# A change to a kernel

A Trainium2 kernel in raw Bass. Each change is traced through the code before it is run; then its result is given, and at the end why.

## The inputs

From the reference program:

~~~python
kernel_name = 'mk_sandwich_d1_jaxref_r4_b61a87'
_drawn_inputs = setup_inputs
def setup_inputs(seed: int=0):
    np.random.seed(seed)
    _w = jnp.asarray
    def _L0_attn_setup():
        import jax, jax.numpy as jnp
        import numpy as np
        N_IN = 256
        KSIZE = 31
        PAD_L = 30
        HEADS = 16
        key = jax.random.key(seed)
        k1, k2 = jax.random.split(key)
        B, T, C = (2, 512, N_IN)
        x = jax.random.normal(k1, (B, T, C), dtype=jnp.float32)
        w_lin = jax.random.normal(k2, (HEADS * KSIZE, C), dtype=jnp.float32) * (1.0 / np.sqrt(C))
        return {'x': x, 'w_lin': w_lin}
    _L0_attn_in = _L0_attn_setup()
    def _L0_ffn_setup():
        import jax, jax.numpy as jnp
        import numpy as np
        HIDDEN = 256
        MOE_FF = 128
        SHARED_FF = 704
        NUM_EXPERTS = 16
        TOP_K = 2
        NORM_TOPK = True
        key = jax.random.key(seed)
        ks = jax.random.split(key, 8)
        s = 0.02
        return {'layer_input': jax.random.normal(ks[0], (1, 512, HIDDEN), dtype=jnp.float32), 'gate_w': jax.random.normal(ks[1], (NUM_EXPERTS, HIDDEN), dtype=jnp.float32) * s, 'w_gate_up': jax.random.normal(ks[2], (NUM_EXPERTS, HIDDEN, 2 * MOE_FF), dtype=jnp.float32) * s, 'w_down': jax.random.normal(ks[3], (NUM_EXPERTS, MOE_FF, HIDDEN), dtype=jnp.float32) * s, 'shared_w_gate': jax.random.normal(ks[4], (SHARED_FF, HIDDEN), dtype=jnp.float32) * s, 'shared_w_up': jax.random.normal(ks[5], (SHARED_FF, HIDDEN), dtype=jnp.float32) * s, 'shared_w_down': jax.random.normal(ks[6], (HIDDEN, SHARED_FF), dtype=jnp.float32) * s, 'shared_gate_w': jax.random.normal(ks[7], (1, HIDDEN), dtype=jnp.float32) * s}
    _L0_ffn_in = _L0_ffn_setup()
    _d = {'L0_attn_x': _L0_attn_in['x'], 'L0_attn_w_lin': _L0_attn_in['w_lin'], 'L0_ffn_gate_w': _L0_ffn_in['gate_w'], 'L0_ffn_w_gate_up': _L0_ffn_in['w_gate_up'], 'L0_ffn_w_down': _L0_ffn_in['w_down'], 'L0_ffn_shared_w_gate': _L0_ffn_in['shared_w_gate'], 'L0_ffn_shared_w_up': _L0_ffn_in['shared_w_up'], 'L0_ffn_shared_w_down': _L0_ffn_in['shared_w_down'], 'L0_ffn_shared_gate_w': _L0_ffn_in['shared_gate_w']}
    _x0 = _d['L0_attn_x']
    _d['L0_attn_x'] = jax.random.normal(jax.random.fold_in(jax.random.key(seed), 1), (4, 2048, 256), dtype=_x0.dtype)
    del _x0
    return _d
def setup_inputs(seed=0):
    import zlib
    import numpy as np
    out = dict(_drawn_inputs(seed))
    spreads = {}
    factors = {}
    for name, (base, spread) in spreads.items():
        noise = np.random.default_rng([zlib.crc32(name.encode()), seed]).standard_normal(out[name].shape)
        drawn = base * np.exp(spread * noise) if base else spread * noise
        out[name] = jnp.asarray(drawn.astype(out[name].dtype))
    for name, factor in factors.items():
        out[name] = (out[name] * factor).astype(out[name].dtype)
    return out
~~~

## The kernel

This version passes the check below. Parts that the changes do not touch are left out, as marked.

~~~python
from contextlib import ExitStack
import concourse.bass as bass
from concourse import mybir
F32 = mybir.dt.float32
F32R = mybir.dt.float32r
U32 = mybir.dt.uint32
I32 = mybir.dt.int32
ALU = mybir.AluOpType
ACT = mybir.ActivationFunctionType
AX = mybir.AxisListType
P = 128
BATCH, SEQ, C = 4, 2048, 256
T = BATCH * SEQ
HEADS, KS, HC = 16, 31, 16
CC = C // P
J = 32
# ... lines 17 to 24 left out
NT = T // P
FF, E, MF = 704, 16, 128
FT = 6
FL = FF - (FT - 1) * P
GW = 18
TOPK = 2
NBLK = T * TOPK // P + E - 1
# ... lines 32 to 37 stand in the diff
    eng.sem_inc(passed, 1)
def build_program(nc, x, wd, gw, wsh, wdn, we, out):
    first_d = nc.dram_tensor("first_stores", [32, P, 4], F32).ap()
    xn_d = nc.dram_tensor("xn_scratch", [BATCH, NBB + 1, J, C], F32).ap()
    yn_d = nc.dram_tensor("yn_scratch", [NT, P, C], F32).ap()
# ... lines 43 to 50 stand in the diff
        ident = sb("ident", [P, P])
        ones = sb("ones", [P, P])
        neg_half = sb("neg_half", [P, 4])
# ... lines 54 to 62 stand in the diff
        attention(nc, x, wd, gw, xn_d, yn_d, ynt_d, x2_d, ident, ones, neg_half, eps, logits, top, pb)
        sems = {n: ctx.enter_context(nc.semaphore("sh_" + n)) for n in Shared.SEMS}
        yt = sb("yt", [P, 2, 4, CC, P])
# ... lines 66 to 79 stand in the diff
        self.nc, self.logits, self.s_step, self.steps = nc, logits, s_step, 0
        self.iota = sb("iota_i", [P, E], I32)
        self.rev = sb("rev", [P, E])
        self.best = sb("best", [P, TOPK, NT])
        self.which = sb("which", [P, TOPK, NT])
    def done(self, ve, ins):
        self.steps += 1
        ins.then_inc(self.s_step, 1)
        ve.wait_ge(self.s_step, self.steps)
# ... lines 89 to 91 left out
    def find(self, ve, lo, hi, pick, rest):
        v, n = self.nc.vector, hi - lo
        lg = self.logits[:, lo:hi, 0:E]
        rv = self.rev[:, None, :].to_broadcast([P, n, E])
        for k in range(TOPK):
            src = lg if k == 0 else rest[:]
            best, which = self.best[:, k, lo:hi], self.which[:, k, lo:hi]
            self.done(ve, v.tensor_reduce(best, src, AX.X, ALU.max))
            self.done(ve, v.tensor_tensor(pick[:], src, self.over_experts(best, n), ALU.is_equal))
            self.done(ve, v.tensor_tensor(pick[:], pick[:], rv, ALU.mult))
            self.done(ve, v.tensor_reduce(which, pick[:], AX.X, ALU.max))
            if k == 0:
                self.done(ve, v.tensor_tensor(pick[:], rv, self.over_experts(which, n), ALU.is_equal))
                self.done(ve, v.scalar_tensor_tensor(rest[:], pick[:], -3e38, lg, ALU.mult, ALU.add))
def skewed(eng, count, *work):
    lead, lag = max(0, *(o for o, _ in work)), max(0, *(-o for o, _ in work))
    def step(i, q):
        for offset, f in work:
            if not isinstance(i, int) or 0 <= i + offset < count:
                f(i + offset, (q + offset) % 2)
    U = 4 if count - lead - lag >= 8 else 2
    turns = (count - lead - lag) // U
    for i in range(-lead, lag):
        step(i, i % 2)
    with eng.Fori(0, turns) as k:
        for u in range(U):
            step(k * U + (lag + u), (lag + u) % 2)
    for i in range(lag + U * turns, count + lag):
        step(i, i % 2)
def attention(nc, x, wd, gw, xn_d, yn_d, ynt_d, x2_d, ident, ones, neg_half, eps, logits, top, pb):
# ... lines 122 to 124 left out
    with ExitStack() as ctx:
        def sb(name, shape, dt=F32):
            return ctx.enter_context(nc.sbuf_tensor(name, shape, dt))
        def sem(name):
            return ctx.enter_context(nc.semaphore(name))
# ... lines 130 to 168 left out
        block = ctx.enter_context(nc.Block())
# ... lines 170 to 195 left out
        def _(sp):
# ... lines 197 to 249 left out
        def _(po):
# ... lines 251 to 256 left out
            nc.gpsimd.affine_select(out=ident[:], in_=ident[:], compare_op=ALU.not_equal, fill=1.0, base=0,
                                    pattern=[[-1, P]], channel_multiplier=1).then_inc(s["ident_ok"], 1)
            def places(i):
# ... lines 260 to 269 left out
                if 3 <= i < 3 + HS:
                    k = i - 3
                    part = slice(32 * k, 32 * k + 32)
                    po.wait_ge(s["norm_ok"], i + 4)
                    nc.gpsimd.memset(xbd[part, :, :, SLOT_C + k:SLOT_C + k + 1, :], 1.0).then_inc(s["places_ok"], 1)
                    nc.gpsimd.affine_select(out=mask[part, 0], in_=mask[part, 0], compare_op=ALU.is_ge, fill=0.0, base=-2,
                                            pattern=[[-1, J]], channel_multiplier=1).then_inc(s["places_ok"], 1)
                    nc.gpsimd.affine_select(out=mask[part, 1], in_=mask[part, 1], compare_op=ALU.is_ge, fill=0.0, base=0,
                                            pattern=[[1, J]], channel_multiplier=-1).then_inc(s["places_ok"], 1)
                    po.wait_ge(s["places_ok"], 5 + 4 * k)
                    nc.gpsimd.affine_select(out=mask[part, 1], in_=mask[part, 1], compare_op=ALU.is_ge, fill=0.0, base=J - 2,
                                            pattern=[[-1, J]], channel_multiplier=1).then_inc(s["places_ok"], 1)
# ... lines 282 to 410 left out
        def _(act):
# ... lines 412 to 489 left out
        def _(pe):
# ... lines 491 to 563 left out
                at(h, i, taps)
            def product_step(h, i):
                at(h, i - 6, router)
                at(h, i, lambda n: products(n, 0))
# ... lines 568 to 574 stand in the diff
        def sem(name):
            return ctx.enter_context(nc.semaphore(name))
        NBK = NBLK + 1
        rev, best = top.rev, top.best
        pick = sb("pick", [P, NT - top.EARLY, E])
        rest = sb("rest", [P, NT - top.EARLY, E])
        hot = sb("hot", [P, TOPK, NT, E])
        below = sb("below", [P, P])
        below_r = sb("below_r", [P, P], F32R)
# ... lines 584 to 589 stand in the diff
        den = sb("den", [P, NT])
        zs = sb("zs", [P, NT])
        cs = sb("cs", [P, E, NT])
        ones_l = sb("ones_l", [P, E, NT])
# ... lines 594 to 598 left out
        base = sb("base", [P, E])
# ... lines 600 to 602 left out
        passed = sb("passed_b", [P, NBT, E])
# ... lines 604 to 607 left out
        last = sb("last", [1, E])
        s_clear = sem("r_clear")
# ... lines 610 to 616 left out
        s_iota, s_below, s_gap, s_exp, s_hot, s_sums = (
            sem(n) for n in "r_iota r_below r_gap r_exp r_hot r_sums".split())
        block = ctx.enter_context(nc.Block())
        def clear(eng, which):
            eng.wait_ge(s_clear, 2)
            rows = xg_d.rearrange("(b p) c -> b p c", p=P)
# ... lines 623 to 629 stand in the diff
            sp.dma_start(graw[:], wsh).then_inc(s_w_in, 16)
            sp.dma_start(draw[:], wdn).then_inc(s_w_in, 16)
            for n in range(2):
                load_turned(sp, sems, yt, ynt_d, n, n)
            clear(sp, range(E // 2))
        @block.gpsimd
# ... lines 636 to 641 stand in the diff
            nc.gpsimd.affine_select(out=below[:], in_=below[:], compare_op=ALU.is_gt, fill=0.0, base=0,
                                    pattern=[[1, P]], channel_multiplier=-1).then_inc(s_below, 1)
            po.wait_ge(s_split, 2)
            nc.gpsimd.tensor_tensor(gl[:], graw[:], gh[:].bitcast(F32), ALU.subtract)
            nc.gpsimd.tensor_tensor(dl[:], draw[:], dh[:].bitcast(F32), ALU.subtract)
        @block.scalar
        def _(act):
            act.preload_act_table(ACT.Exp)
            nc.scalar.activation(ones_r[:], ones[:], ACT.Copy)
            act.wait_ge(s_below, 2)
            nc.scalar.activation(below_r[:], below[:], ACT.Copy).then_inc(s_below, 1)
            act.wait_ge(s_gap, 1)
            nc.scalar.activation(gap[:], gap[:], ACT.Exp).then_inc(s_exp, 1)
            nc.scalar.activation(zs[:], logits[:, :, E], ACT.Exp, scale=-1.0).then_inc(s_exp, 1)
            act.wait_ge(s_w_in, 32)
            nc.scalar.activation(gh[:], graw[:], ACT.Copy).then_inc(s_split, 1)
            nc.scalar.activation(dh[:], draw[:], ACT.Copy).then_inc(s_split, 1)
            clear(act, range(E // 2, E + 1))
        @block.tensor
        def _(pe):
            pe.wait_ge(s_below, 3)
            pe.wait_ge(s_hot, 1)
            hb = both[:].rearrange("p t e -> p (t e)")
            for k in range(2):
                nc.tensor.matmul(pb[k][:], below_r[:], hb[:, 512 * k:512 * k + 512], start=True, stop=True).then_inc(s_sums, 1)
            for k in range(2):
                nc.tensor.matmul(pb[2 + k][:], ones_r[:], hb[:, 512 * k:512 * k + 512], start=True, stop=True).then_inc(s_sums, 1)
            pe.wait_ge(s_turn, 1)
            for k in range(NBT):
                ins = nc.tensor.matmul(pb[4][0:1, k * P:(k + 1) * P], bcol[:, k:k + 1], ident[:], start=True, stop=True)
            ins.then_inc(s_turn, 1)
        @block.vector
        def _(ve):
# ... lines 675 to 682 stand in the diff
                done(v.tensor_tensor(hot[:, k], rev[:, None, :].to_broadcast([P, NT, E]),
                                     top.over_experts(top.which[:, k], NT), ALU.is_equal))
            v.tensor_tensor(both[:], hot[:, 0], hot[:, 1], ALU.add).then_inc(s_hot, 1)
# ... lines 686 to 697 stand in the diff
                                   pb[2 + k][:].rearrange("p (t e) -> p e t", e=E)))
            done(v.tensor_tensor_scan(upto[:].rearrange("p e t -> p (e t)"), ones_l[:].rearrange("p e t -> p (e t)"),
                                      cs[:].rearrange("p e t -> p (e t)"), 0.0, ALU.mult, ALU.add))
# ... lines 701 to 714 left out
            v.tensor_copy(clear_i[:], clear_f[:]).then_inc(s_clear, 1)
# ... lines 716 to 736 left out
SHARED_CHUNKS = T // 512 // 2
# ... lines 738 to 741 left out
class Shared:
    SEMS = "yt_in0 yt_in1 yh_ok yl_ok gu_full sg_ok hf_ok hh_ok hl_ok dn_full so_ok".split()
    def __init__(self, ctx, nc, name, sems, base, split, yt, ynt_d, shgate, so, pb):
        def sb(n, shape, dt=F32):
            return ctx.enter_context(nc.sbuf_tensor(name + n, shape, dt))
        self.nc, self.base, self.ynt_d, self.shgate, self.so, self.pb = nc, base, ynt_d, shgate, so, pb
        self.gh, self.gl, self.dh, self.dl = split
        self.yt = yt
        self.yh = sb("yh", [P, 2, CC, 512], F32R)
        self.yl = sb("yl", [P, 2, CC, 512], F32R)
        self.sg = sb("sg", [P, 2, 512])
# ... lines 753 to 766 left out
    def load_yt(self, sp, i, q):
# ... lines 768 to 796 left out
        up = self.pb[2 * k + 1][:] if m < FT - 1 else self.pb[2 * k][FL:2 * FL, :]
# ... lines 798 to 828 left out
    def products(self, pe):
        def chunk(i, q, first=False, last=False):
# ... lines 831 to 833 left out
            for m in range(FT):
                if m + 2 < FT:
                    self.gate_up(pe, i, q, m + 2)
                elif not last:
# ... lines 838 to 851 stand in the diff
        block = ctx.enter_context(nc.Block())
        @block.sync
# ... lines 854 to 865 stand in the diff
                    sp.dma_start(eraw[:, k:k + 1], we[bass.ds(i * EPC + k, 1)].rearrange("e p w -> p e w")
                                 ).then_inc(s[f"e_in{k}"], 16)
            def store(i, q):
# ... lines 869 to 892 stand in the diff
            def chunk(i, q, first=False, last=False):
                if first:
                    sh.split_high(act, i, q)
                for m in range(FT):
                    sh.silu(act, i, q, m)
                    if m == 1 and not first:
                        act.wait_ge(s["so_out"], (i - 1) * 16 + 16)
                        sh.leave(act, i - 1, 1 - q)
                    if m == 2 and not last:
                        sh.split_high(act, i + 1, 1 - q)
                    if m in (3, 4):
                        act.wait_ge(s[f"e_in{m - 3}"], i * 16 + 16)
                        nc.scalar.activation(eh[:, bass.ds(i * EPC + m - 3, 1)], eraw[:, m - 3:m - 2], ACT.Copy).then_inc(s["e_hi"], 1)
                if last:
                    act.wait_ge(s["so_out"], i * 16 + 16)
                    sh.leave(act, i, q)
            sh.chunks(act, chunk)
        @block.vector
        def _(ve):
            sh.credits(ve)
            ve.sem_inc(s["e_lo"], EPC)
# ... lines 914 to 923 stand in the diff
                        sh.split_low(ve, i + 1, 1 - q)
                    if m in (4, 5):
                        e = i * EPC + m - 4
                        ve.wait_ge(s["e_hi"], e + 1)
                        nc.vector.tensor_tensor(el[:, bass.ds(e, 1)], eraw[:, m - 4:m - 3], eh[:, bass.ds(e, 1)].bitcast(F32),
                                                ALU.subtract).then_inc(s["e_lo"], 1)
# ... lines 930 to 934 left out
                chunk(k * 2 + 3, 1)
            chunk(SHARED_CHUNKS - 2, 0)
            chunk(SHARED_CHUNKS - 1, 1, last=True)
# ... lines 938 to 944 stand in the diff
            return ctx.enter_context(nc.sbuf_tensor(name, shape, dt))
# ... lines 946 to 952 stand in the diff
        hm = sb("ehm", [P, 2, P])
# ... lines 954 to 967 stand in the diff
                step(n, n % R)
            with eng.Fori(0, (TO - FROM) // R) as i:
                if enter:
                    enter(i * R + FROM, FROM % R)
                for u in range(R):
                    step(i * R + FROM + u, (FROM + u) % R)
            if enter:
# ... lines 975 to 980 stand in the diff
                    f(n + ahead, (r + ahead) % R)
# ... lines 982 to 1003 stand in the diff
            def turn_x(b, r):
                pe.wait_ge(xg_in[r], (b - r) * (16 // R) + 16)
                for c in range(CC):
                    ins = nc.tensor.transpose(px[r % 2][:, c * P:(c + 1) * P], xg[:, r, c * P:(c + 1) * P], ident[:])
                ins.then_inc(s["x_full"], 1)
# ... lines 1009 to 1015 left out
            def find(_, r):
                if words:
                    w, shift = words.pop(0)
                    held[r] = (w >> shift) & (E - 1)
# ... lines 1020 to 1023 left out
            def gate_up(b, r):
# ... lines 1025 to 1032 left out
                ins.then_inc(s["gu_full"], 1)
            def turn_h(b, r):
                pe.wait_ge(s["hm_ok"], b + 3)
                nc.tensor.transpose(ph[r % 2][:, 0:P], hm[:, r % 2], ident[:]).then_inc(s["ht_full"], 1)
            def down(b, r):
                e = held[r]
                pe.wait_ge(s["hl_ok"], b + 3)
                pe.wait_ge(s["yo_ok"], b + 1)
# ... lines 1041 to 1043 left out
                ins.then_inc(s["y_full"], 1)
            load_words(0)
            steps(pe, lambda n, r: parts(n, r, (2, turn_x), (1, gate_up), (0, turn_h), (-1, down), (2, find)), enter)
        @block.scalar
        def _(act):
            act.preload_act_table(ACT.Silu)
# ... lines 1050 to 1055 stand in the diff
            def h_high(b, r):
                act.wait_ge(s["ht_full"], b + 1)
                nc.scalar.activation(hh[:, r % 2], ph[r % 2][:, 0:P], ACT.Copy).then_inc(s["hh_ok"], 1)
            steps(act, lambda n, r: parts(n, r, (2, x_high), (1, silu), (0, h_high)))
        @block.vector
        def _(ve):
            for name in ("xl_ok", "hm_ok", "hl_ok", "yo_ok"):
                ve.sem_inc(s[name], 2)
            def x_low(b, r):
                ve.wait_ge(s["xh_ok"], b + 1)
# ... lines 1066 to 1081 stand in the diff
        def sb(name, shape, dt=F32):
            return ctx.enter_context(nc.sbuf_tensor(name, shape, dt))
        so = sb("cso", [P, G, C])
        kept = sb("ckept", [P, G, C])
        y = sb("cy", [P, 2, G, TOPK, C])
# ... lines 1087 to 1100 stand in the diff
        def first_tile(v, i):
            return i * G + v * (NT // 2)
        @block.sync
        def _(sp):
            for v in range(2):
                sp.dma_start(first_d[8 + v], ones[:, 0:4]).then_inc(s[f"o_out{v}"], 16)
            def load_yt(i, q):
                sh.load_yt(sp, i, q)
            def load_x2(v):
                def f(i, q):
                    sp.wait_ge(s[f"o_ok{v}"], i * G + G)
# ... lines 1112 to 1117 stand in the diff
                sp.dma_start(kept[:], sh_d[bass.ds(i * G, G)].rearrange("t p c -> p t c")).then_inc(s["kept_in"], 16)
            def store(v):
                def f(i, q):
                    sp.wait_ge(s[f"o_ok{v}"], i * G + 2 * G)
# ... lines 1122 to 1141 stand in the diff
                    nc.gpsimd.tensor_tensor(rstd[:, v, k:k + 2], mv[:, v, k:k + 2, 1], eps[:, 0:2], ALU.add).then_inc(s[f"var_ok{v}"], 1)
                nc.gpsimd.tensor_tensor(shift[:, v], zero[:], mv[:, v, :, 0], ALU.subtract).then_inc(s[f"var_ok{v}"], 1)
                po.wait_ge(s[f"var_ok{v}"], i * 3 + 3)
                for k in range(0, G, 2):
# ... lines 1146 to 1158 stand in the diff
        def _(act):
            act.preload_act_table(ACT.Silu)
            def centred(v, i):
                act.wait_ge(s[f"norm_ok{v}"], i + 1)
                for k in range(G):
                    nc.scalar.activation(ff[:, v, k], ff[:, v, k], ACT.Identity, scale=rstd[:, v, k:k + 1],
                                         bias=shift[:, v, k:k + 1]).then_inc(s[f"z_ok{v}"], 1)
# ... lines 1166 to 1180 left out
                    sh.leave(act, i, q)
                    centred(1, i)
            sh.chunks(act, chunk)
        @block.vector
# ... lines 1185 to 1211 stand in the diff
                    nc.vector.bn_aggr(mv[:, v, k], st[:, v, k]).then_inc(s[f"mv_ok{v}"], 1)
            def finish(v, i):
                ve.wait_ge(s[f"x2_in{v}"], i * 16 + 16)
                ve.wait_ge(s[f"o_out{v}"], i * 16 + 16)
                for k in range(G):
                    ve.wait_ge(s[f"z_ok{v}"], i * G + k + 1)
# ... lines 1218 to 1225 stand in the diff
                    if m == 0 and not first and not (isinstance(i, int) and i < 2):
                        finish(1, i - 2)
                    if m == 1 and not first:
# ... lines 1229 to 1235 stand in the diff
                        sh.split_low(ve, i + 1, 1 - q)
                    if m == 4:
# ... lines 1238 to 1245 stand in the diff
                    finish(0, i)
                    sums(1, i, range(G))
                    finish(1, i)
            chunk(0, 0, first=True)
# ... lines 1250 to 1256 left out
        def _(pe):
            sh.products(pe)
def _layouts(i):
    import numpy as np
    taps = i["L0_attn_w_lin"].reshape(HEADS, KS, C)
    ring = np.concatenate([taps, taps[:, KS - 1:]], 1)[:, [(k - 1) % J for k in range(2 * J)]]
    ring = ring.reshape(HEADS, 2 * J, HS, NG, HC).swapaxes(3, 4).reshape(HEADS, 2 * J, C)
# ... lines 1264 to 1266 left out
    gate, up = i["L0_ffn_shared_w_gate"], i["L0_ffn_shared_w_up"]
    rows = [a[m * P:(m + 1) * P] for m in range(FT) for a in (gate, up)]
    wsh = np.concatenate(rows, 0).T.reshape(CC, P, 2 * FF).transpose(1, 0, 2)
    dn = np.concatenate([i["L0_ffn_shared_w_down"].T, np.zeros((FT * P - FF, C), "f")], 0)
    wdn = dn.reshape(FT, P, C).transpose(1, 0, 2)
    gu = i["L0_ffn_w_gate_up"].reshape(E, CC, P, 2 * MF).transpose(0, 2, 1, 3).reshape(E, P, CC * 2 * MF)
    we = np.concatenate([gu, i["L0_ffn_w_down"]], 2)
# ... lines 1274 to 1286 left out
~~~

## The check

Each version is built for the chip and then run in the instruction-level simulator with its race detector on. The run must end, and the outputs must be finite and agree with the reference within bounds. A version can fail by a data race, a semaphore race, a deadlock, NaN or inf, wrong values, a read of memory that it has not written, or a refusal by the build. The simulator fills memory that was never written with NaN and refuses most reads of bytes that still belong to an earlier tile. The race detector takes semaphore waits and drains, with what follows from them, as order. Queue order serves between TensorE's matmuls and transposes, except in the row-tile case below; on another engine it does not order a compute instruction's write after an earlier compute instruction's read, whatever the distance. It also counts as data races, when nothing orders them, two engines on one PSUM bank and 32-partition quadrant, reads included; two matmuls from different row tiles of one tiling mode into one bank and quadrant; and two Pool instructions in which different Q7 cores both read or both write the same 16 partitions, the cores being counted from each operand's start partition. A wait on an engine's compute instruction covers its earlier compute instructions. Most reads of SBUF or PSUM bytes last written under another tensor's name are refused, padding included.

## Change 1, to the kernel above

~~~diff
--- before.py
+++ after.py
@@ -32,6 +32,7 @@
 SLOTS = (NBLK + 1) * P
 SPARE = NBLK + 1 + E
 PACK, PACK_BITS = 5, 4
+ROW = C + 2
 EPS = 1e-5
 def wait_apart(eng, passed, sem, value):
     eng.wait_ge(sem, value)
@@ -43,8 +44,8 @@
     ynt_d = nc.dram_tensor("ynt_scratch", [NT, P, CC, P], F32).ap()
     x2_d = nc.dram_tensor("x2_scratch", [NT, P, C], F32).ap()
     sh_d = nc.dram_tensor("shared_scratch", [NT // 2, P, C], F32).ap()
-    xg_d = nc.dram_tensor("sorted_rows", [(SPARE + E) * P, C], F32).ap()
-    yg_d = nc.dram_tensor("expert_rows", [SLOTS, C], F32).ap()
+    xg_d = nc.dram_tensor("sorted_rows", [(SPARE + E) * P, ROW], F32).ap()
+    y_d = nc.dram_tensor("expert_rows", [TOPK * T, C], F32).ap()
     with ExitStack() as ctx:
         def sb(name, shape, dt=F32):
             return ctx.enter_context(nc.sbuf_tensor(name, shape, dt))
@@ -54,9 +55,9 @@
         eps = sb("eps", [P, 4])
         logits = sb("logits", [P, NT, GW])
         slots = sb("slots", [P, NT, TOPK], U32)
-        share = sb("share", [P, NT, TOPK])
+        tag = sb("tag", [P, NT, TOPK, 2])
         shgate = sb("shgate", [P, NT])
-        no_row = sb("no_row", [P, C])
+        no_row = sb("no_row", [P, ROW])
         block_expert = sb("block_expert", [1, NBLK + 1 + PACK], I32)
         pb = [ctx.enter_context(nc.psum_tensor(f"bank{i}", [P, 512], F32)) for i in range(8)]
         top = TopTwo(nc, logits, sb, ctx.enter_context(nc.semaphore("top_step")))
@@ -66,14 +67,14 @@
         cleared = ctx.enter_context(nc.semaphore("cleared"))
         split = [sb(name, shape, F32R) for name, shape in
                  (("gh", [P, CC, 2 * FF]), ("gl", [P, CC, 2 * FF]), ("dh", [P, FT, C]), ("dl", [P, FT, C]))]
-        routing(nc, logits, slots, share, shgate, block_expert, no_row, xg_d, cleared, sems, yt, ynt_d, ident, ones,
+        routing(nc, logits, slots, tag, shgate, block_expert, no_row, xg_d, cleared, sems, yt, ynt_d, ident, ones,
                 wsh, wdn, split, top, pb)
         with ExitStack() as inner:
             eh = inner.enter_context(nc.sbuf_tensor("eh", [P, E, 3 * C], F32R))
             el = inner.enter_context(nc.sbuf_tensor("el", [P, E, 3 * C], F32R))
-            shared_and_scatter(nc, sems, we, split, eh, el, yt, ynt_d, yn_d, xg_d, first_d, slots, shgate, sh_d, cleared, pb)
-            experts(nc, sems, eh, el, yt, ynt_d, first_d, xg_d, yg_d, ident, ones, block_expert, pb)
-        shared_and_combine(nc, sems, split, yt, first_d, ynt_d, x2_d, yg_d, sh_d, ones, neg_half, eps, slots, share, shgate, out, pb)
+            shared_and_scatter(nc, sems, we, split, eh, el, yt, ynt_d, yn_d, xg_d, first_d, slots, tag, shgate, sh_d, cleared, pb)
+            experts(nc, sems, eh, el, yt, ynt_d, first_d, xg_d, y_d, ident, ones, block_expert, pb)
+        shared_and_combine(nc, sems, split, yt, first_d, ynt_d, x2_d, y_d, sh_d, ones, neg_half, eps, shgate, out, pb)
 class TopTwo:
     EARLY = NT - 8
     def __init__(self, nc, logits, sb, s_step):
@@ -568,7 +569,7 @@
                 at(h, i - 5, turn_yn)
                 at(h, i, lambda n: products(n, 1))
             flow(taps_step, product_step)
-def routing(nc, logits, slots, share, shgate, block_expert, no_row, xg_d, cleared, sems, yt, ynt_d, ident, ones, wsh, wdn, split, top, pb):
+def routing(nc, logits, slots, tag, shgate, block_expert, no_row, xg_d, cleared, sems, yt, ynt_d, ident, ones, wsh, wdn, split, top, pb):
     with ExitStack() as ctx:
         def sb(name, shape, dt=F32):
             return ctx.enter_context(nc.sbuf_tensor(name, shape, dt))
@@ -584,6 +585,8 @@
         ones_r = sb("ones_r", [P, P], F32R)
         NBT = -(-NBK // P)
         blk_i = sb("blk_i", [P, NBT], I32)
+        row_i = sb("row_i", [P, NT, TOPK], I32)
+        beyond = sb("beyond", [P, 1], I32)
         blk = sb("blk", [P, NBT])
         both = sb("both", [P, NT, E], F32R)
         gap = sb("gap", [P, NT])
@@ -623,7 +626,7 @@
             for e in which:
                 b = eng.value_load(clear_i[0:1, e:e + 1], min_val=0, max_val=SPARE + E - 1 if e < E else SPARE - E)
                 n = 1 if e < E else E
-                eng.dma_start(rows[bass.ds(b, n)].rearrange("b p c -> p b c"), no_row[:, None, :].to_broadcast([P, n, C])
+                eng.dma_start(rows[bass.ds(b, n)].rearrange("b p c -> p b c"), no_row[:, None, :].to_broadcast([P, n, ROW])
                               ).then_inc(cleared, 16)
         @block.sync
         def _(sp):
@@ -636,6 +639,8 @@
         def _(po):
             nc.gpsimd.memset(no_row[:], 0.0).then_inc(s_clear, 1)
             nc.gpsimd.iota(blk_i[:], pattern=[[P, NBT]], base=0, channel_multiplier=1).then_inc(s_iota, 1)
+            nc.gpsimd.iota(row_i[:], pattern=[[TOPK * P, NT], [1, TOPK]], base=0, channel_multiplier=TOPK).then_inc(s_iota, 1)
+            nc.gpsimd.iota(beyond[:], pattern=[[0, 1]], base=TOPK * T, channel_multiplier=0).then_inc(s_iota, 1)
             nc.gpsimd.memset(below[:], 1.0).then_inc(s_below, 1)
             nc.gpsimd.memset(ones_l[:], 1.0).then_inc(s_iota, 1)
             po.wait_ge(s_below, 1)
@@ -675,8 +680,11 @@
             def done(ins):
                 top.done(ve, ins)
             v = nc.vector
-            ve.wait_ge(s_iota, 1)
+            ve.wait_ge(s_iota, 3)
+            ve.wait_ge(s_clear, 1)
             done(v.tensor_copy(blk[:], blk_i[:]))
+            done(v.tensor_copy(tag[:, :, :, 0], row_i[:]))
+            done(v.tensor_copy(no_row[:, C:C + 1], beyond[:]))
             done(v.memset(bexp[:, NBK:], 0.0))
             top.find(ve, top.EARLY, NT, pick, rest)
             for k in range(TOPK):
@@ -686,12 +694,12 @@
             v.tensor_tensor(gap[:], best[:, 1], best[:, 0], ALU.subtract).then_inc(s_gap, 1)
             ve.wait_ge(s_exp, 2)
             done(v.tensor_scalar(den[:], gap[:], 1.0, None, ALU.add))
-            done(v.reciprocal(share[:, :, 0], den[:]))
-            done(v.tensor_tensor(share[:, :, 1], gap[:], share[:, :, 0], ALU.mult))
+            done(v.reciprocal(tag[:, :, 0, 1], den[:]))
+            done(v.tensor_tensor(tag[:, :, 1, 1], gap[:], tag[:, :, 0, 1], ALU.mult))
             done(v.tensor_scalar(zs[:], zs[:], 1.0, None, ALU.add))
             done(v.reciprocal(shgate[:], zs[:]))
             ve.wait_ge(s_sums, 4)
-            ve.wait_ge(s_iota, 2)
+            ve.wait_ge(s_iota, 4)
             half = NT // 2
             for k in range(2):
                 done(v.tensor_copy(cs[:, :, half * k:half * k + half],
@@ -838,14 +846,13 @@
                     self.gate_up(pe, i + 1, 1 - q, m + 2 - FT)
                 self.down(pe, i, q, m)
         self.chunks(pe, chunk)
-def shared_and_scatter(nc, sems, we, split, eh, el, yt, ynt_d, yn_d, xg_d, first_d, slots, shgate, sh_d, cleared, pb):
+def shared_and_scatter(nc, sems, we, split, eh, el, yt, ynt_d, yn_d, xg_d, first_d, slots, tag, shgate, sh_d, cleared, pb):
     with ExitStack() as ctx:
         EPC = E // SHARED_CHUNKS
         TPC = NT // SHARED_CHUNKS
         eraw = ctx.enter_context(nc.sbuf_tensor("eraw", [P, EPC, 3 * C], F32))
-        yr = ctx.enter_context(nc.sbuf_tensor("yr", [P, TPC // 2, 2, C], F32))
-        sl = ctx.enter_context(nc.sbuf_tensor("sl", [P, 2, TPC // 2, 2, TOPK], U32))
-        names = "passed e_in0 e_in1 e_hi e_lo yr_in0 yr_in1 yr_in2 yr_in3 sl_ok sc_out0 sc_out1 sc_out2 sc_out3 so_out".split()
+        yr = ctx.enter_context(nc.sbuf_tensor("yr", [P, 2, 2, TOPK, ROW], F32))
+        names = "passed e_in0 e_in1 e_hi e_lo yr_in0 yr_in1 tag_ok sc_out0 sc_out1 so_out".split()
         s = {n: ctx.enter_context(nc.semaphore("s_" + n)) for n in names}
         so = ctx.enter_context(nc.sbuf_tensor("sso", [P, 4, C], F32))
         sh = Shared(ctx, nc, "s_", sems, 0, split, yt, ynt_d, shgate, so, pb)
@@ -854,12 +861,15 @@
         def _(sp):
             def load_yt(i, q):
                 sh.load_yt(sp, i, q)
-            def load_rows(i, q):
-                for t in range(TPC // 2):
-                    if not isinstance(i, int) or i > 0:
-                        sp.wait_ge(s[f"sc_out{t}"], i * 64)
-                    sp.dma_start(yr[:, t], yn_d[bass.ds(i * TPC + 2 * t, 2)].rearrange("t p c -> p t c")
-                                 ).then_inc(s[f"yr_in{t}"], 16)
+            def load_rows(part):
+                def f(i, q):
+                    for t in range(2):
+                        if part or not isinstance(i, int) or i > 0:
+                            sp.wait_ge(s[f"sc_out{t}"], i * 128 + part * 64)
+                        for k in range(TOPK):
+                            sp.dma_start(yr[:, t, :, k, 0:C], yn_d[bass.ds(i * TPC + 4 * part + 2 * t, 2)].rearrange("t p c -> p t c")
+                                         ).then_inc(s[f"yr_in{t}"], 16)
+                return f
             def load_experts(i, q):
                 for k in range(EPC):
                     sp.wait_ge(s["e_lo"], i * EPC + k + 1)
@@ -869,24 +879,25 @@
                 sp.wait_ge(sems["so_ok"], i * 4 + 4)
                 sp.dma_start(sh_d[bass.ds(i * 4, 4)].rearrange("t p c -> p t c"), so[:]).then_inc(s["so_out"], 16)
             sp.dma_start(first_d[30], shgate[:, 0:4]).then_inc(s["so_out"], 16)
-            skewed(sp, SHARED_CHUNKS, (2, load_yt), (1, load_rows), (1, load_experts), (-1, store))
+            skewed(sp, SHARED_CHUNKS, (2, load_yt), (1, load_rows(0)), (1, load_experts), (-1, store), (1, load_rows(1)))
             sp.wait_ge(s["so_out"], SHARED_CHUNKS * 16 + 16)
         @block.gpsimd
         def _(po):
             po.wait_ge(cleared, 16 * (E + 1))
-            with po.Fori(0, SHARED_CHUNKS // 2) as h:
-                for q in range(2):
-                    i = h * 2 + q
-                    for t in range(TPC // 2):
-                        po.wait_ge(s["sl_ok"], i * (TPC // 2) + t + 1)
-                        wait_apart(po, s["passed"], s[f"yr_in{t}"], i * 16 + 16)
-                        for u in range(2):
-                            for k in range(TOPK):
-                                nc.gpsimd.indirect_dma_start(
-                                    out=xg_d, out_offset=bass.IndirectOffsetOnAxis(ap=sl[:, q, t, u, k:k + 1], axis=0),
-                                    in_=yr[:, t, u], in_offset=None).then_inc(s[f"sc_out{t}"], 16)
-            for t in range(TPC // 2):
-                po.wait_ge(s[f"sc_out{t}"], SHARED_CHUNKS * 64)
+            for n in range(NT // 2):
+                t = n % 2
+                if n > 1:
+                    wait_apart(po, s["passed"], s[f"sc_out{t}"], n // 2 * 64)
+                nc.gpsimd.tensor_copy(yr[:, t, :, :, C:ROW], tag[:, 2 * n:2 * n + 2]).then_inc(s["tag_ok"], 1)
+                wait_apart(po, s["passed"], s["tag_ok"], n + 1)
+                wait_apart(po, s["passed"], s[f"yr_in{t}"], (n // 2 + 1) * 32)
+                for u in range(2):
+                    for k in range(TOPK):
+                        nc.gpsimd.indirect_dma_start(
+                            out=xg_d, out_offset=bass.IndirectOffsetOnAxis(ap=slots[:, 2 * n + u, k:k + 1], axis=0),
+                            in_=yr[:, t, u, k], in_offset=None).then_inc(s[f"sc_out{t}"], 16)
+            for t in range(2):
+                po.wait_ge(s[f"sc_out{t}"], NT // 4 * 64)
         @block.scalar
         def _(act):
             act.preload_act_table(ACT.Silu)
@@ -914,10 +925,6 @@
             def chunk(i, q, first=False, last=False):
                 if first:
                     sh.split_low(ve, i, q)
-                for t in range(TPC // 2):
-                    if not isinstance(i, int) or i > 1:
-                        ve.wait_ge(s[f"sc_out{t}"], (i - 1) * 64)
-                    nc.vector.tensor_copy(sl[:, q, t], slots[:, bass.ds(i * TPC + 2 * t, 2), :]).then_inc(s["sl_ok"], 1)
                 for m in range(FT):
                     sh.gated(ve, i, q, m)
                     if m == 3 and not last:
@@ -938,7 +945,7 @@
         @block.tensor
         def _(pe):
             sh.products(pe)
-def experts(nc, sems, eh, el, yt, ynt_d, first_d, xg_d, yg_d, ident, ones, block_expert, pb):
+def experts(nc, sems, eh, el, yt, ynt_d, first_d, xg_d, y_d, ident, ones, block_expert, pb):
     NBK = NBLK + 1
     with ExitStack() as ctx:
         def sb(name, shape, dt=F32):
@@ -946,7 +953,8 @@
         def sem(name):
             return ctx.enter_context(nc.semaphore(name))
         R = 8
-        xg = sb("xg", [P, R, C])
+        xg = sb("xg", [P, R, ROW])
+        to = sb("to", [P, R, 1], U32)
         xh = sb("xh", [P, 2, C], F32R)
         xl = sb("xl", [P, 2, C], F32R)
         sg = sb("esg", [P, 2, P])
@@ -954,14 +962,14 @@
         hh = sb("ehh", [P, 2, P], F32R)
         hl = sb("ehl", [P, 2, P], F32R)
         yo = sb("yo", [P, R, C])
-        names = "x_full xh_ok xl_ok gu_full sg_ok hm_ok ht_full hh_ok hl_ok y_full yo_ok".split()
+        names = "passed x_full xh_ok to_ok xl_ok gu_full sg_ok hm_ok ht_full hh_ok hl_ok y_full yo_ok".split()
         s = {n: sem("e_" + n) for n in names}
         xg_in = [sem(f"e_xg_in{k}") for k in range(R)]
         yo_out = [sem(f"e_yo_out{k}") for k in range(R)]
         block = ctx.enter_context(nc.Block())
         px, pg, ph, py = pb[0:2], pb[2:4], pb[4:6], pb[6:8]
         AHEAD = R - 2
-        FROM = 1
+        FROM = R + 1
         TO = FROM + (NBK - AHEAD - FROM) // R * R
         def steps(eng, step, enter=None):
             for n in range(-2, FROM):
@@ -975,6 +983,9 @@
                 enter(TO, TO % R)
             for n in range(TO, NBK + 1):
                 step(n, n % R)
+        def scattered(eng, b, r):
+            if not isinstance(b, int) or b >= R:
+                eng.wait_ge(yo_out[r], (b - r) * (16 // R))
         def parts(n, r, *work):
             for ahead, f in work:
                 if not isinstance(n, int) or 0 <= n + ahead < NBK:
@@ -982,22 +993,26 @@
         @block.sync
         def _(sp):
             def load(b, r):
-                sp.wait_ge(s["x_full"], b + 1)
+                if not isinstance(b, int) or b >= R:
+                    sp.wait_ge(s["hm_ok"], b + 3 - R)
                 sp.dma_start(xg[:, r], xg_d[bass.ds(b * P, P)] if not isinstance(b, int) else xg_d[b * P:b * P + P]
                              ).then_inc(xg_in[r], 16)
-            def store(b, r):
-                sp.wait_ge(s["yo_ok"], b + 3)
-                sp.dma_start(yg_d[bass.ds(b * P, P)] if not isinstance(b, int) else yg_d[b * P:b * P + P], yo[:, r]
-                             ).then_inc(yo_out[r], 16)
             for b in range(AHEAD - 2):
                 load(b, b)
-            for k in range(R):
-                sp.dma_start(first_d[17 + k], ones[:, 0:4]).then_inc(yo_out[k], 16)
             for q in range(2):
                 load_turned(sp, sems, yt, ynt_d, SHARED_CHUNKS + q, q)
-            steps(sp, lambda n, r: parts(n, r, (AHEAD, load), (-1, store)))
+            steps(sp, lambda n, r: parts(n, r, (AHEAD, load)))
+        @block.gpsimd
+        def _(po):
+            def scatter(b, r):
+                po.wait_ge(s["to_ok"], b + 1)
+                wait_apart(po, s["passed"], s["yo_ok"], b + 3)
+                nc.gpsimd.indirect_dma_start(out=y_d, out_offset=bass.IndirectOffsetOnAxis(ap=to[:, r], axis=0),
+                                             in_=yo[:, r], in_offset=None, bounds_check=TOPK * T - 1, oob_is_err=False
+                                             ).then_inc(yo_out[r], 16)
+            steps(po, lambda n, r: parts(n, r, (-1, scatter)))
             for k in range(R):
-                sp.wait_ge(yo_out[k], 16 + NBK // R * 16)
+                po.wait_ge(yo_out[k], NBK // R * 16)
         @block.tensor
         def _(pe):
             pe.sem_inc(s["x_full"], R)
@@ -1050,6 +1065,8 @@
             def x_high(b, r):
                 act.wait_ge(s["x_full"], b + 1 + R)
                 nc.scalar.activation(xh[:, r % 2], px[r % 2][:, 0:C], ACT.Copy).then_inc(s["xh_ok"], 1)
+                scattered(act, b, r)
+                nc.scalar.activation(to[:, r], xg[:, r, C:C + 1], ACT.Copy).then_inc(s["to_ok"], 1)
             def silu(b, r):
                 act.wait_ge(s["gu_full"], b + 1)
                 nc.scalar.activation(sg[:, r % 2], pg[r % 2][:, 0:MF], ACT.Silu).then_inc(s["sg_ok"], 1)
@@ -1066,16 +1083,17 @@
                 nc.vector.tensor_tensor(xl[:, r % 2], px[r % 2][:, 0:C], xh[:, r % 2].bitcast(F32), ALU.subtract).then_inc(s["xl_ok"], 1)
             def gated(b, r):
                 ve.wait_ge(s["sg_ok"], b + 1)
-                nc.vector.tensor_tensor(hm[:, r % 2], sg[:, r % 2], pg[r % 2][:, MF:2 * MF], ALU.mult).then_inc(s["hm_ok"], 1)
+                nc.vector.scalar_tensor_tensor(hm[:, r % 2], sg[:, r % 2], xg[:, r, C + 1:ROW], pg[r % 2][:, MF:2 * MF],
+                                               ALU.mult, ALU.mult).then_inc(s["hm_ok"], 1)
             def h_low(b, r):
                 ve.wait_ge(s["hh_ok"], b + 1)
                 nc.vector.tensor_tensor(hl[:, r % 2], ph[r % 2][:, 0:P], hh[:, r % 2].bitcast(F32), ALU.subtract).then_inc(s["hl_ok"], 1)
             def leave(b, r):
                 ve.wait_ge(s["y_full"], b + 1)
-                ve.wait_ge(yo_out[r], (b - r) * (16 // R) + 16)
+                scattered(ve, b, r)
                 nc.vector.tensor_copy(yo[:, r], py[r % 2][:, 0:C]).then_inc(s["yo_ok"], 1)
             steps(ve, lambda n, r: parts(n, r, (2, x_low), (1, gated), (0, h_low), (-1, leave)))
-def shared_and_combine(nc, sems, split, yt, first_d, ynt_d, x2_d, yg_d, sh_d, ones, neg_half, eps, slots, share, shgate, out, pb):
+def shared_and_combine(nc, sems, split, yt, first_d, ynt_d, x2_d, y_d, sh_d, ones, neg_half, eps, shgate, out, pb):
     out_t = out.rearrange("a (n p) c -> (a n) p c", p=P)
     G = 4
     with ExitStack() as ctx:
@@ -1087,14 +1105,13 @@
         x2 = sb("cx2", [P, 2, G, C])
         ff = sb("cff", [P, 2, G, C])
         o = sb("co", [P, 2, G, C])
-        sl = sb("csl", [P, 2, G, TOPK], U32)
         st = sb("cst", [P, 2, G, 6])
         mv = sb("cmv", [P, 2, G, 2])
         rstd = sb("crstd", [P, 2, G])
         shift = sb("cshift", [P, 2, G])
         zero = sb("czero", [P, G])
         names = ["passed", "vpassed", "zeros", "kept_in"] + [f"{n}{v}" for v in range(2) for n in
-                 "sl_ok y_in x2_in s1_ok s2_ok st_ok mv_ok var_ok dev_ok norm_ok z_ok o_ok o_out".split()]
+                 "add_ok y_in x2_in s1_ok st_ok mv_ok var_ok dev_ok norm_ok z_ok o_ok o_out".split()]
         s = {n: ctx.enter_context(nc.semaphore("c_" + n)) for n in names}
         sh = Shared(ctx, nc, "c_", sems, SHARED_CHUNKS, split, yt, ynt_d, shgate, so, pb)
         block = ctx.enter_context(nc.Block())
@@ -1112,6 +1129,13 @@
                     sp.dma_start(x2[:, v], x2_d[bass.ds(first_tile(v, i), G)].rearrange("t p c -> p t c")
                                  ).then_inc(s[f"x2_in{v}"], 16)
                 return f
+            y_t = y_d.rearrange("(t p k) c -> p t (k c)", k=TOPK, p=P)
+            def load_y(v):
+                def f(i, q):
+                    if not isinstance(i, int) or i > 0:
+                        sp.wait_ge(s[f"s1_ok{v}"], i * G)
+                    sp.dma_start(y[:, v].rearrange("p g k c -> p g (k c)"), y_t[:, bass.ds(first_tile(v, i), G)]).then_inc(s[f"y_in{v}"], 16)
+                return f
             def load_kept(i, q):
                 if not isinstance(i, int) or i > 0:
                     sp.wait_ge(s["s1_ok0"], i * G)
@@ -1122,20 +1146,18 @@
                     sp.dma_start(out_t[bass.ds(first_tile(v, i), G)].rearrange("t p c -> p t c"), o[:, v]
                                  ).then_inc(s[f"o_out{v}"], 16)
                 return f
-            skewed(sp, SHARED_CHUNKS, (2, load_yt), (0, load_kept), (-2, store(1)), (-1, load_x2(1)), (-1, store(0)), (0, load_x2(0)))
+            skewed(sp, SHARED_CHUNKS, (2, load_yt), (0, load_kept), (0, load_y(0)), (-2, store(1)), (-1, load_x2(1)), (-1, store(0)),
+                   (0, load_x2(0)), (0, load_y(1)))
             for v in range(2):
                 sp.wait_ge(s[f"o_out{v}"], 16 + SHARED_CHUNKS * 16)
         @block.gpsimd
         def _(po):
             nc.gpsimd.memset(zero[:], 0.0).then_inc(s["zeros"], 1)
             po.wait_ge(s["zeros"], 1)
-            def gather(v, i):
-                wait_apart(po, s["passed"], s[f"sl_ok{v}"], i + 1)
+            def adds(v, i):
+                po.wait_ge(s[f"y_in{v}"], i * 16 + 16)
                 for k in range(G):
-                    for j in range(TOPK):
-                        nc.gpsimd.indirect_dma_start(out=y[:, v, k, j], out_offset=None, in_=yg_d,
-                                                     in_offset=bass.IndirectOffsetOnAxis(ap=sl[:, v, k, j:j + 1], axis=0)
-                                                     ).then_inc(s[f"y_in{v}"], 16)
+                    nc.gpsimd.tensor_tensor(y[:, v, k, 0], y[:, v, k, 0], y[:, v, k, 1], ALU.add).then_inc(s[f"add_ok{v}"], 1)
             def scales(v, i):
                 po.wait_ge(s[f"mv_ok{v}"], i * G + G)
                 for k in range(0, G, 2):
@@ -1146,13 +1168,13 @@
                     nc.gpsimd.tensor_tensor(rstd[:, v, k:k + 2], rstd[:, v, k:k + 2], neg_half[:, 0:2], ALU.pow).then_inc(s[f"dev_ok{v}"], 1)
                 po.wait_ge(s[f"dev_ok{v}"], i * 2 + 2)
                 nc.gpsimd.tensor_tensor(shift[:, v], shift[:, v], rstd[:, v], ALU.mult).then_inc(s[f"norm_ok{v}"], 1)
-            gather(0, 0)
-            gather(1, 0)
+            adds(0, 0)
+            adds(1, 0)
             with po.Fori(0, SHARED_CHUNKS - 1) as i:
                 scales(0, i)
-                gather(0, i + 1)
+                adds(0, i + 1)
                 scales(1, i)
-                gather(1, i + 1)
+                adds(1, i + 1)
             scales(0, SHARED_CHUNKS - 1)
             scales(1, SHARED_CHUNKS - 1)
         @block.scalar
@@ -1185,27 +1207,20 @@
         def _(ve):
             for v in range(2):
                 ve.sem_inc(s[f"o_ok{v}"], G)
-            def find(v, i):
-                nc.vector.tensor_copy(sl[:, v], slots[:, bass.ds(first_tile(v, i), G), :]).then_inc(s[f"sl_ok{v}"], 1)
             def sums(v, i, tiles):
                 def each():
                     return ((k, first_tile(v, i) + k, i * G + k) for k in tiles)
                 if 0 in tiles:
-                    ve.wait_ge(s[f"y_in{v}"], (i + 1) * (16 * G * TOPK))
                     if v == 0:
                         ve.wait_ge(s["kept_in"], i * 16 + 16)
                 for k, m, c in each():
                     ve.wait_ge(s[f"o_ok{v}"], c + 1)
                     if v == 1:
                         ve.wait_ge(sems["so_ok"], NT // 2 + c + 1)
-                    nc.vector.scalar_tensor_tensor(ff[:, v, k:k + 1], y[:, v, k, 0:1], share[:, bass.ds(m, 1), 0],
-                                                   (so if v else kept)[:, k:k + 1], ALU.mult, ALU.add).then_inc(s[f"s1_ok{v}"], 1)
+                    ve.wait_ge(s[f"add_ok{v}"], c + 1)
+                    nc.vector.tensor_tensor(ff[:, v, k], y[:, v, k, 0], (so if v else kept)[:, k], ALU.add).then_inc(s[f"s1_ok{v}"], 1)
                 for k, m, c in each():
                     ve.wait_ge(s[f"s1_ok{v}"], c + 1)
-                    nc.vector.scalar_tensor_tensor(ff[:, v, k], y[:, v, k, 1], share[:, bass.ds(m, 1), 1], ff[:, v, k],
-                                                   ALU.mult, ALU.add).then_inc(s[f"s2_ok{v}"], 1)
-                for k, m, c in each():
-                    ve.wait_ge(s[f"s2_ok{v}"], c + 1)
                     nc.vector.bn_stats(st[:, v, k], ff[:, v, k]).then_inc(s[f"st_ok{v}"], 1)
                 for k, m, c in each():
                     wait_apart(ve, s["vpassed"], s[f"st_ok{v}"], c + 1)
@@ -1218,8 +1233,6 @@
                     nc.vector.tensor_tensor(o[:, v, k], ff[:, v, k], x2[:, v, k], ALU.add).then_inc(s[f"o_ok{v}"], 1)
             def chunk(i, q, first=False, last=False):
                 if first:
-                    find(0, 0)
-                    find(1, 0)
                     sh.split_low(ve, i, q)
                 for m in range(FT):
                     sh.gated(ve, i, q, m)
@@ -1229,7 +1242,6 @@
                         sums(1, i - 1, (0, 1))
                     if m == 2 and not first:
                         sums(1, i - 1, (2, 3))
-                        find(1, i)
                     if m == 3 and not first:
                         finish(0, i - 1)
                     if m == 3 and not last:
@@ -1238,8 +1250,6 @@
                         sums(0, i, (0, 1))
                     if m == 5:
                         sums(0, i, (2, 3))
-                        if not last:
-                            find(0, i + 1)
                     sh.hidden_low(ve, i, q, m)
                 if last:
                     finish(1, i - 1)
~~~

### Trace

1. Hunks in order.
 - `ROW = C + 2` = 258. `xg_d` gets 258-wide rows; `yg_d` becomes `y_d` [16384, 256].
 - `tag` [P,64,2,2] replaces `share`; `no_row` becomes [P,258].
 - Routing: `row_i`, `beyond`, two more `s_iota` increments, waits 3 and 4, a DVE write into `no_row`.
 - Scatter phase: `yr` [P,2,2,2,258], `load_rows(part)`, unrolled Pool loop, `tag_ok`; `sl`, `sl_ok` and four-way semaphores go.
 - Experts: `xg` widened, `to` [P,8,1] U32, `FROM` = 9, load waits on `hm_ok`, Pool scatter replaces the SP store, `gated` multiplies by the weight.
 - Combine: `load_y`, Pool `adds`, `add_ok`; gathers, `find`, `s2_ok` go.

2. Indices. `row_i` is 256n + k + 2p, i.e. (128n + p)·2 + k. `"(t p k) c -> p t (k c)"` reads the same row, and the k,c merge is contiguous because k steps 256. `beyond` is 16384, one past `TOPK * T - 1`. All values are exact in fp32.

3. Routing semaphores. Pool issues `blk_i`, `row_i`, `beyond`, then `ones_l` on `s_iota`. Does `wait_ge(s_iota, 3)` cover the third? Completion is counted in Pool's order and a wait covers earlier instructions; 4 covers `ones_l`. DVE's `wait_ge(s_clear, 1)` can only be met by the memset, since the other increment is DVE's own later `clear_i` copy. The write to `no_row[:, C:C+1]` passes through `done`, so the clears, held at `s_clear` 2, follow it. The weight column stays 0.

4. Shares. `tag[:, :, 0, 1]` is 1/den and `tag[:, :, 1, 1]` is gap times that, each behind `done`. Column 0 is written for all 64 tiles. Pool reads `tag` in the next block, after its `cleared` wait, which depends on the later `clear_i`.

5. Space. `yr` goes from 8192 to 8256 bytes, `xg` likewise, `tag` adds 512, `row_i` adds 512 in routing. Growth is small; the total cannot be formed.

6. Scatter slots. Pair n has t = n%2 and use m = n//2. SP's tiles i·8+4·part+2t give m = 2i+part, and its wait i·128+part·64 is m·64. Each use raises `sc_out` by four DMAs, 64. First trip: n=0, no wait, copy, `tag_ok` 1, `yr_in0` 32. Middle, n=9: t=1, m=4, waits `sc_out1` 256, `tag_ok` 10, `yr_in1` 160. Last, n=31: `sc_out1` 960, `yr_in1` 512; final wait 16·64 = 1024.
 Can two loads on one semaphore satisfy 32 early? Both must finish to reach it, and the following pair waits on `sc_out`.

7. Does the tag copy race with the row loads? The loads write 0:C, the copy C:ROW: disjoint bytes. The copy's overwrite of an earlier use waits `sc_out`. `tag_ok` orders the copy before the scatter on Pool, where the Trainium skill states that program order does not order the cores.

8. Deadlock in the scatter phase? `skewed` has lead 2, lag 1, U=2, two turns: steps −2..0, 1..4, 5..8. `load_rows(1)` of chunk 0 blocks SP on `sc_out` 64, supplied by Pool from rows just loaded and the finished clears. `load_experts` precedes it and Pool waits on no compute engine, so SP always resumes. The removed DVE block carried only `sc_out` waits guarding `sl`; `slots` is now read directly and nothing rewrites it here.

9. All `xg_d` bytes read by experts: token rows are written 258 wide; pad rows by `no_row` 258 wide, and the 16-block clear covers the tail of 144. Pads carry index 16384 and are dropped by `oob_is_err=False`; every real row of `y_d` has exactly one writer.

10. Experts' loop. `TO` = 9 + 129//8·8 = 137, equal to the old 1 + 137//8·8. Dynamic n runs 9..136, so scatter b is at least 8 (the reason for `FROM = R + 1`) and load b at most 142. The tail loads 143 and scatters to 143. `find` in the prologue now takes blocks 0..10 rather than 0..2. Does `load_words(0)` hold eleven? `if words:` suggests another branch, but those lines are left out. `enter` keeps residue `FROM % R` = 1.

11. `xg` reuse. Load b≥8 waits `hm_ok` b−5, credit 2 plus block b−8. That DVE instruction reads the weight. It waited `sg_ok`, issued on ACT after `to` for the same block (x_high at step b−2, silu at b−1), and ACT waited `gu_full`, later on PE than the transposes. All three readers are covered. The data reach ACT and DVE through `x_full` and PE's `xg_in` wait.

12. `to` and `yo`. Scatter b waits `to_ok` b+1 and `yo_ok` b+3 (credit 2). Rewriters call `scattered`: (b−r)·2 is 16 per previous use. At b=8, r=0 that is 16; at b=143, r=7 it is 272; the final wait is 18·16 = 288. The SP credits on `yo_out` are removed and every count drops with them. x_high(b) needs scatter b−8, whose ACT work ended at step b−8, so no cycle appears.

13. Operand legality. `scalar_tensor_tensor` has `sg` in SBUF, a [P,1] SBUF scalar and one PSUM tensor. The Trainium skill's PSUM page allows at most one PSUM tensor input to VectorE, and starts are all partition 0. ACT Copy to U32 is in SBUF. Weighting the hidden row before the linear down product is equivalent; pads give zero.

14. Combine bytes. `load_y` waits `s1_ok` i·4. That DVE add waited `add_ok` per tile, so Pool's reads of both halves are also finished. `y_in` counts 16 per load, waited i·16+16. `bn_stats` waits `s1_ok`, now the last write of `ff`.

15. Does Pool's new order lock? Chunk i: sums(1,i−1) needs adds(1,i−1), from `load_y(1)` at the end of SP step i−1; everything ahead of it there is fed by DVE chunk i−1 up to m=3. sums(0,i) at m=4 needs `load_y(0)` i, placed before step i's stores and behind only `load_kept` and `load_yt`. Pool reaches adds(0,i) after scales(0,i−1), from sums in chunk i−1. Last chunk: adds(1,7) needs `s1_ok1` 28, from sums(1,6) at m=1,2 of chunk 7; scales(0,7) and (1,7) come after. It drains.

16. Weighing. No printed line shows a fault. The riskiest new access is the reuse of `xg` with its two extra readers, closed by `sp.wait_ge(s["hm_ok"], b + 3 - R)`. The residue is the hidden word supply for the longer prologue and the dropped-index scatter. The forecast is that the version will pass.

Verdict before the run: it passes the check (chance of passing: 77 in 100).

### Result

The version passed the check. It also gave the right result on a Trainium2 chip.

## Why change 1 passed

A near version failed with a data race:

~~~text
RaceCondition: Single-core race (core 0)
WRITE(expert_rows) without proper synchronization with prior op WRITE(expert_rows) that updates e_yo_out0 to 288, but this WRITE only waited on e_yo_out0 >= 272. Both are SDMA packets (numbered per (queue, engine) ring, over the whole run, in the order their producers registered them): prior is packet #264 on SWDGE queue 0 (qPoolDynamic) engine 4; current is packet #265 on SWDGE queue 0 (qPoolDynamic) engine 4: same ring (engine 4), but no packet from #264 up to (not including) #265 carries DMB or WB, and a bit on the later packet itself orders nothing before it. Remedy: DMB or WB on the earli [cut]
[cut]
~~~

From that version to this one (the hunks that bear on the fault; 2 others are left out):

~~~diff
--- before.py
+++ after.py
@@ -46,5 +46,5 @@
     sh_d = nc.dram_tensor("shared_scratch", [NT // 2, P, C], F32).ap()
     xg_d = nc.dram_tensor("sorted_rows", [(SPARE + E) * P, ROW], F32).ap()
-    y_d = nc.dram_tensor("expert_rows", [TOPK * T + P, C], F32).ap()
+    y_d = nc.dram_tensor("expert_rows", [TOPK * T, C], F32).ap()
     with ExitStack() as ctx:
         def sb(name, shape, dt=F32):
@@ -641,5 +641,5 @@
             nc.gpsimd.iota(blk_i[:], pattern=[[P, NBT]], base=0, channel_multiplier=1).then_inc(s_iota, 1)
             nc.gpsimd.iota(row_i[:], pattern=[[TOPK * P, NT], [1, TOPK]], base=0, channel_multiplier=TOPK).then_inc(s_iota, 1)
-            nc.gpsimd.iota(dump_i[:], pattern=[[0, 1]], base=TOPK * T, channel_multiplier=1).then_inc(s_iota, 1)
+            nc.gpsimd.iota(beyond[:], pattern=[[0, 1]], base=TOPK * T, channel_multiplier=0).then_inc(s_iota, 1)
             nc.gpsimd.memset(below[:], 1.0).then_inc(s_below, 1)
             nc.gpsimd.memset(ones_l[:], 1.0).then_inc(s_iota, 1)
@@ -685,5 +685,5 @@
             done(v.tensor_copy(blk[:], blk_i[:]))
             done(v.tensor_copy(tag[:, :, :, 0], row_i[:]))
-            done(v.tensor_copy(no_row[:, C:C + 1], dump_i[:]))
+            done(v.tensor_copy(no_row[:, C:C + 1], beyond[:]))
             done(v.memset(bexp[:, NBK:], 0.0))
             top.find(ve, top.EARLY, NT, pick, rest)
@@ -1009,5 +1009,6 @@
                 wait_apart(po, s["passed"], s["yo_ok"], b + 3)
                 nc.gpsimd.indirect_dma_start(out=y_d, out_offset=bass.IndirectOffsetOnAxis(ap=to[:, r], axis=0),
-                                             in_=yo[:, r], in_offset=None).then_inc(yo_out[r], 16)
+                                             in_=yo[:, r], in_offset=None, bounds_check=TOPK * T - 1, oob_is_err=False
+                                             ).then_inc(yo_out[r], 16)
             steps(po, lambda n, r: parts(n, r, (-1, scatter)))
             for k in range(R):
~~~

The riskiest place is the experts' scatter, where up to eight blocks' writes to `y_d` may be in flight. `scattered` orders a block only after the block eight earlier, so neighbouring blocks must write different rows. Real rows do: `row_i` gives 256n + 2p + k, one index per token and choice. Pad rows get 16384 from `beyond`, past the bound 16383, and `bounds_check=TOPK * T - 1, oob_is_err=False` drops them.

In the near version `dump_i` used `channel_multiplier=1`, so the pad at partition p in every block wrote row 16384 + p of a longer `y_d`. Within one block these rows differ; across blocks they coincide. The message fits: the 18th use of slot 0 (block 136) raises `e_yo_out0` to 288, while the later write knew only 272, the count that block 136's own users of slot 0 waited for. The later write is likely block 137; the message names no block. The rule is in the message and on the DMA skill page: the same ring does not by itself order two writes. The message names barrier bits, which none of these packets carries; an order that the kernel can state is a wait on the completion semaphore.

What the near version does on a chip is not run.

The trace in hindsight. The forecast was right. Step 9 decided it: pads "carry index 16384 and are dropped", and each real row "has exactly one writer". The recounts hold: slot values 256, 160, 960, 512 and 1024 in step 6; `TO` 137 and blocks 8 to 143 in step 10; 272 and 288 in step 12; 28 in step 15. Step 16 ranked `xg` reuse as riskiest, while the near run shows that the pad writes were the narrow place; step 9 did close them. Step 10 left the word supply for blocks 0 to 10 to left-out lines; the passing check and the chip's right result settle that doubt, and the dropped-index doubt of step 16.

To carry over. When a store becomes an indirect scatter with several DMAs in flight, check where padding rows go: a dump row shared by unordered DMAs is a write race, even on one ring, unless the bounds check drops those rows.
